# A change to a kernel

A Trainium2 kernel in Tile. Each change is traced through the code before it is run; then its result is given, and at the end why.

## The inputs

From the reference program:

~~~python
kernel_name = 'mk_hybrid_d1_jaxref_r8_c8e238'
~~~

The reference program's inputs, by name, type and shape:

~~~text
L0_attn_a_x: float32 [4, 512, 256]
L0_attn_a_W_Q: float32 [16, 256, 128]
L0_attn_a_W_K: float32 [16, 256, 128]
L0_attn_a_W_V: float32 [16, 256, 128]
L0_attn_a_W_O: float32 [16, 128, 256]
L0_attn_a_b_Q: float32 [16, 128]
L0_attn_a_b_K: float32 [16, 128]
L0_attn_a_b_V: float32 [16, 128]
L0_attn_a_b_O: float32 [256]
L0_attn_b_Wqa: float32 [256, 64]
L0_attn_b_Wqb: float32 [64, 3072]
L0_attn_b_Wkva: float32 [256, 128]
L0_attn_b_Wkvb: float32 [64, 4096]
L0_attn_b_Wout: float32 [2048, 256]
L0_ffn_conv_w: float32 [256, 2]
L0_ffn_Wq: float32 [256, 128]
L0_ffn_Wk: float32 [256, 128]
L0_ffn_Wv: float32 [256, 256]
L0_ffn_Wg: float32 [256, 256]
L0_ffn_router_w: float32 [16, 16, 2]
L0_ffn_Wout: float32 [256, 256]
~~~

## The kernel

This version passes the check below. Parts that the changes do not touch are left out, as marked.

~~~python
# ... lines 1 to 3 stand in the diff
import concourse.bass as bass
import concourse.tile as tile
from concourse import mybir
from concourse._compat import with_exitstack
from concourse.masks import make_causal_mask, make_identity
F32 = mybir.dt.float32
I32 = mybir.dt.int32
AF = mybir.ActivationFunctionType
ALU = mybir.AluOpType
# ... lines 13 to 15 left out
P = 128
B, S, D = 4, 512, 256
NT = S // P
DC = D // P
H = 16
DH = 128
RANK = 64
NOPE, ROPE, VDIM = 128, 64, 128
QHEAD = NOPE + ROPE
HDK, HDV = 8, 16
DK, DV = 128, 256
NIN = 2 * DK + 2 * DV + H
EPS = 1e-5
MASK = -1e30
@with_exitstack
def network(ctx: ExitStack, tc: tile.TileContext, ins: dict, out: bass.AP):
    nc = tc.nc
    const = ctx.enter_context(tc.tile_pool(name="const", bufs=1))
    xpool = ctx.enter_context(tc.tile_pool(name="x", bufs=1))
    xtpool = ctx.enter_context(tc.tile_pool(name="xT", bufs=4))
    lnpool = ctx.enter_context(tc.tile_pool(name="ln", bufs=2))
    gpool = ctx.enter_context(tc.tile_pool(name="g", bufs=1))
# ... lines 38 to 40 left out
    dram = ctx.enter_context(tc.tile_pool(name="dram", bufs=1, space=DRAM))
# ... lines 42 to 44 left out
    def ps_tp():
        return psum.tile([P, 512], F32, tag="tp", name="ps_tp", bufs=2)
# ... lines 47 to 56 left out
    for i in range(2):
        slots.update({f"wq{i}": S, f"wk{i}": S, f"wv{i}": 2 * S, f"wo{i}": 2 * S})
        slots.update({f"qT{i}": S, f"kT{i}": S, f"v{i}": 4 * S, f"probs{i}": 4 * S})
        slots.update({f"squares{i}": 5 * D, f"turned{i}": 5 * D})
    for i in range(4):
        slots[f"zT{i}"] = 2 * S
    def slot(tag, name, cols=None):
        return wpool.tile([P, slots[tag]], F32, tag=tag, name=name)[:, : cols or slots[tag]]
    def load_x(b):
        for t in range(NT):
# ... lines 67 to 72 left out
    minus_half = const.tile([P, 8], F32, name="minus_half")
    nc.gpsimd.memset(minus_half, -0.5)
    def new_xT():
        return xtpool.tile([P, DC, S], F32, tag="xT", name="xT")
    def run(job):
        for _ in job:
            pass
    class Lane:
        def __init__(self):
            self.jobs = []
        def add(self, *jobs):
            self.jobs.extend(jobs)
        def step(self):
            while self.jobs:
                try:
                    return next(self.jobs[0])
                except StopIteration:
                    self.jobs.pop(0)
    norms, work = Lane(), Lane()
    last_lane = [work]
    def beside(times=1):
        for _ in range(times):
# ... lines 95 to 116 stand in the diff
                xn, x[b][t], AF.Identity, bias=shift[:, t : t + 1], scale=rstd[:, t : t + 1]
            )
            return xn
        def transpose(t, xn):
            pt = ps_tp()
            for c in range(DC):
# ... lines 123 to 129 stand in the diff
            yield
            for i in range(2):
                transpose(t + i, normed[i])
            yield
        take(xT)
    Q = 32
    NQ = P // Q
    NB = NT * (NT + 1) // 2
    first_block = [k * NT - k * (k - 1) // 2 for k in range(NT)]
    def attention_full(events, prologue, prologue_end):
        HG = 4
        units = [(b, h) for b in range(B) for h in range(H)]
        n = len(units)
        wq, wk, wv, wo = {}, {}, {}, {}
        def load_pair(p, w):
            h = 2 * p % H
            name = "wq" if w is wq else "wk"
            w[p] = slot(f"{name}{p % 2}", name).rearrange("p (c n) -> p c n", c=DC)
            nc.sync.dma_start(w[p], ins["a_" + name][:, :, h * DH : (h + 2) * DH])
        def load_values(g):
            h = HG * g % H
            wv[g] = slot(f"wv{g % 2}", "wv").rearrange("p (c n) -> p c n", c=DC)
            nc.sync.dma_start(wv[g], ins["a_wv"][:, :, h * DH : (h + HG) * DH])
        def load_output(g):
            h = HG * g % H
            wo[g] = slot(f"wo{g % 2}", "wo").rearrange("p (h n) -> p h n", h=HG)
            nc.sync.dma_start(wo[g], ins["a_wo"][:, h : h + HG, :])
        load_values(0)
        load_pair(0, wq)
# ... lines 159 to 161 left out
        load_pair(1, wq)
        load_values(1)
        bo = slot("bo", "bo")
# ... lines 165 to 172 left out
        def keep(b):
            def take(xT):
                xTs[b] = xT
            return take
        def take_bias(b):
            def take():
# ... lines 179 to 183 left out
        values, queries, keys, probs, squares, turned, zTs = {}, {}, {}, {}, {}, {}, {}
# ... lines 185 to 198 left out
        def project(u, w):
            b, h = units[u]
            ps = ps_mm()
            for c in range(DC):
                nc.tensor.matmul(
                    ps,
                    lhsT=w[u // 2][:, c, (u % 2) * DH : (u % 2 + 1) * DH],
                    rhs=xTs[b][:, c, :],
                    start=(c == 0),
                    stop=(c == DC - 1),
                )
            if w is wq:
                queries[u] = slot(f"qT{u % 2}", "qT")
                nc.scalar.activation(
                    queries[u], ps, AF.Identity, bias=bq[:, h : h + 1], scale=scale
                )
            else:
                keys[u] = slot(f"kT{u % 2}", "kT")
                nc.vector.tensor_scalar(keys[u], ps, bias[:, 1, h : h + 1], None, ALU.add)
        def score(u, t):
            if t == 0:
                pr = slot(f"probs{u % 2}", "probs").rearrange("p (t k) -> p t k", t=NT)
                nmax = small.tile([P, 4], F32, tag="nmax", name="nmax")
                total = small.tile([P, 4], F32, tag="total", name="total")
                probs[u] = pr, nmax, total
            pr, nmax, total = probs[u]
            m = (t + 1) * P
            ps = ps_sc()
            nc.tensor.matmul(
                ps[:, :m],
                lhsT=queries[u][:, t * P : (t + 1) * P],
                rhs=keys[u][:, :m],
                start=True,
                stop=True,
            )
            nc.vector.tensor_tensor_reduce(
                ps[:, :m], ps[:, :m], mask[:, S - m :], -1.0, 3.0e38, ALU.add, ALU.min, nmax[:, t : t + 1]
            )
            nc.scalar.activation(
                pr[:, t, :m],
                ps[:, :m],
                AF.Exp,
                bias=nmax[:, t : t + 1],
                scale=-1.0,
                accum_out=total[:, t : t + 1],
            )
        def divide(u):
            pr, _, total = probs[u]
# ... lines 247 to 253 left out
        def turn(u, k):
            if k == 0:
                squares[u] = slot(f"squares{u % 2}", "squares")
            f, m = first_block[k], NT - k
            nc.vector.transpose(
                squares[u].rearrange("p (j n b) -> p n j b", j=NQ, b=Q)[:, f : f + m],
                probs[u][0][:, k:, k * P : (k + 1) * P].rearrange("p t (j b) -> p t j b", b=Q),
            )
        def carry(u):
# ... lines 263 to 266 left out
            rows = way.rearrange("(i q) (j n) -> j q i n", i=NQ, j=NQ)
# ... lines 268 to 271 left out
        def mix(u):
# ... lines 273 to 286 left out
            if u % 2 == 0:
                pair = slot(f"zT{u // 2 % 4}", "zT").rearrange(
# ... lines 289 to 294 left out
        def output(g, t):
            b = HG * g // H
            po = ps_mm()
            for i in range(HG):
                nc.tensor.matmul(
                    po[:, :D],
                    lhsT=zTs[HG * g + i][:, t].rearrange("p i b -> p (i b)"),
                    rhs=wo[g][:, i, :],
                    start=(i == 0),
                    stop=(i == HG - 1),
                )
            nc.vector.tensor_tensor(x[b][t], x[b][t], po[:, :D], ALU.add)
        groups = n // HG
        def load(i):
# ... lines 309 to 311 left out
            pair = (i + 3) // 2
# ... lines 313 to 371 left out
    HT = NT // 2
    gslots = dict(w0=HT * DV, w1=HT * DV, cx=DC * HT * P, q=HT * DK, gd=HT * (DV + H))
    gslots.update({f"kv{l}": HT * (DK + DV) for l in range(B)})
    def wide(tag, half, name=None, cols=None):
        tile_ = gpool.tile([P, gslots[tag]], F32, tag=f"{tag}_{half}", name=name or tag)
        return tile_[:, : cols or gslots[tag]]
    def gated_weights():
# ... lines 379 to 394 left out
        nc.gpsimd.affine_select(
            per_head, per_head, [[-P, DC], [HDV, H]], ALU.is_ge, 0.0, base=HDV - 1, channel_multiplier=-1
# ... lines 397 to 399 left out
        diff = gpool.tile([P, DC], F32, name="diff")
        nc.vector.tensor_tensor(diff, rw[:, :, 0], rw[:, :, 1], ALU.subtract)
        for c in range(DC):
            nc.vector.tensor_scalar(
                per_head[:, c, :], per_head[:, c, :], diff[:, c : c + 1], None, ALU.mult
# ... lines 405 to 424 left out
        yield
        mean = gpool.tile([P, DC, H], F32, name="mean")
        for c in range(DC):
            by_head = w_in[:, c, 2 * DK : 2 * DK + DV].rearrange("p (h d) -> p h d", d=HDV)
            nc.vector.tensor_reduce(mean[:, c, :], by_head, AX.X, ALU.add)
            nc.vector.tensor_scalar(mean[:, c, :], mean[:, c, :], 1.0 / HDV, None, ALU.mult)
            nc.vector.tensor_tensor(
                by_head, by_head, mean[:, c, :].unsqueeze(2).to_broadcast([P, H, HDV]), ALU.subtract
# ... lines 433 to 444 stand in the diff
            )
        yield
        if l:
            for c in range(DC):
                nc.vector.scalar_tensor_tensor(
# ... lines 450 to 464 stand in the diff
                    nc.tensor.matmul(
                        ps[:, : hi - lo],
                        lhsT=cx[:, c, i * P : (i + 1) * P],
                        rhs=w_in[:, c, lo:hi],
                        start=(c == 0),
                        stop=(c == DC - 1),
                    )
                if lo:
                    nc.scalar.copy(gd[:, i, :], ps[:, : DV + H])
                else:
                    nc.scalar.copy(q[:, i, :], ps[:, :DK])
                    nc.scalar.copy(kv[:, i, :], ps[:, DK:])
                yield
        gate, dl = gd[:, :, :DV], gd[:, :, DV:]
# ... lines 479 to 492 stand in the diff
                nc.gpsimd.tensor_tensor(tmp[dst], a_, b_, ALU.mult)
                if dst == 1:
                    yield
            yield
            nc.gpsimd.tensor_tensor(lo, tmp[0], tmp[1], ALU.subtract)
# ... lines 498 to 527 stand in the diff
            nc.vector.tensor_copy(count, e[:, 0])
        nc.vector.reciprocal(count, count)
        nc.vector.tensor_scalar(gap, gap, 1.0, HDK**-0.5 / 4, ALU.add, ALU.mult)
        nc.vector.tensor_tensor(gap, gap, count, ALU.mult)
        turn_q = rotate(q) if l else iter(())
        next(turn_q, None)
        yield
        nc.vector.scalar_tensor_tensor(gate, thg, 1.0, gate, ALU.add, ALU.mult)
# ... lines 536 to 564 stand in the diff
        if l:
            weigh(nc.gpsimd, part[1], 1)
        yield
        if l > 1:
            weigh(nc.gpsimd, part[2], 2)
        if l:
            nc.vector.tensor_tensor(o, o, part[1], ALU.add)
            yield
        if l > 2:
            weigh(nc.vector, part[1], 3)
            yield
        for m in range(2, l + 1):
# ... lines 577 to 591 stand in the diff
        )
        nc.gpsimd.tensor_tensor(o, o, gate, ALU.mult)
        yield
        for _ in range(3):
            nc.vector.tensor_tensor(square, root, root, ALU.mult)
# ... lines 597 to 607 stand in the diff
                )
        nc.scalar.copy(oT.rearrange("p t n -> p (t n)"), pt)
        yield
        for i, t in enumerate(tiles):
            po = ps_mm()
            for c in range(DC):
                nc.tensor.matmul(
                    po[:, :D],
                    lhsT=oT[:, i, c * P : (c + 1) * P],
# ... lines 617 to 620 left out
            nc.vector.tensor_tensor(x[l][t], x[l][t], po[:, :D], ALU.add)
            if after:
                after(l, t)
            yield
    def in_turn(*jobs):
        jobs = list(jobs)
        while jobs:
            for job in list(jobs):
                try:
                    next(job)
                    yield
                except StopIteration:
                    jobs.remove(job)
    OCT = H // 8
    lower, upper = slice(0, RANK), slice(RANK, P)
    tables = dram.tile([P, 3 * S], F32, name="tables")
    to_queries = dram.tile([P, OCT * S], F32, name="to_queries")
    to_output = [dram.tile([P, 4 * D], F32, name=f"to_output{o}") for o in range(OCT)]
    def lowrank_weights():
        cos, sin = wide("kv0", 0, "cos", S), wide("kv0", 1, "sin", S)
        wkv_flat = wide("kv1", 0, "wkv", S)
        wkv = wkv_flat.rearrange("p (c a i r) -> p c a i r", c=DC, a=2, i=2)
        pe = ins["b_wqpe"].rearrange("r i (o s p) d -> r i o s p d", s=2, p=4)
        wqT, wkT, wvT, queries, wq = [], [], [], [], []
# ... lines 645 to 653 left out
        places = [("kv1", 1), ("kv2", 0), ("kv2", 1), ("kv3", 0), ("kv3", 1), ("q", 0)]
        for i, place in enumerate(places):
            h0, h1 = 3 * i, min(H, 3 * i + 3)
            part = wide(*place, "wout", (h1 - h0) * D).rearrange("p (h d) -> p h d", d=D)
# ... lines 658 to 660 left out
        for i in range(2):
            nc.sync.dma_start(wkv[:, :, 0, i, :], ins["b_wkva"][:, :, :RANK])
            for block in range(2):
                for odd in range(2):
                    to = block * 32 + odd * 16
                    at = odd * 32 + block * 16
                    rows = slice(i * RANK + to, i * RANK + to + 16)
# ... lines 668 to 675 left out
        for o in range(OCT):
            for i in range(2):
                for block in range(2):
                    for odd in range(2):
                        to = block * 32 + odd * 16
                        at = odd * 32 + block * 16
# ... lines 682 to 694 left out
            nc.scalar.copy(wq[o][lower], ps[lower, :].rearrange("r (s p k) -> r p s k", s=2, p=4))
            yield
        for i, part in enumerate((cos, sin, wkv_flat)):
            nc.sync.dma_start(tables[:, i * S : (i + 1) * S], part)
        yield
        for o in range(OCT):
            nc.sync.dma_start(to_queries[:, o * S : (o + 1) * S], queries[o])
        yield
        outs = []
        for q in range(H // 4):
            outs.append(wide(f"w{q // 2}", q % 2, "wvo"))
            ps = ps_mm()
            for j in range(2):
                for i, half in enumerate((lower, upper)):
                    h = 4 * q + 2 * i + j
                    nc.tensor.matmul(
                        ps[half, j * D : (j + 1) * D],
# ... lines 712 to 716 left out
            nc.scalar.copy(outs[q], ps)
            yield
        for q in range(H // 4):
            nc.sync.dma_start(to_output[q // 2][:, q % 2 * S : (q % 2 + 1) * S], outs[q])
        yield
    def attention_lowrank(xTs, events):
        scale = 1.0 / math.sqrt(QHEAD)
        partner = [(i + 16) % 32 for i in range(32)]
# ... lines 725 to 744 stand in the diff
            lw["wkv"] = wkv.rearrange("p (c a i r) -> p c a i r", c=DC, a=2, i=2)
        def load_last():
            lw["wvo"] = []
            for o in range(OCT):
                part = slot(f"wo{o}", "wvo")
                nc.sync.dma_start(part, to_output[o])
                lw["wvo"].append(part.rearrange("p (i d) -> p i d", i=4))
        def buffers():
            mask = lw["mask"] = slot("mask", "mask_b")
            nc.gpsimd.memset(mask[:, : S - 32], 0.0)
            for h in range(4):
                nc.gpsimd.tensor_copy(mask[h * 32 : (h + 1) * 32, S - 32 :], causal[:32, :32])
            lw["probs"] = {}
            lw["probsT"] = {}
        def split(tag, k):
            flat = slot(tag, f"probsT{k}")
            lw["probsT"][k] = flat[:, : 2 * S].rearrange("p (b q) -> p b q", b=2)
            return flat[:, 2 * S :]
        def probs_of(t, parts):
            m = (t + 1) * P
            lw["probs"][t] = [part[:, i : i + m] for part in parts for i in range(0, part.shape[-1], m)]
            for i in range(3):
                nc.gpsimd.memset(lw["probs"][t][i][:, t * P + (i + 1) * 32 :], 0.0)
# ... lines 768 to 775 stand in the diff
            nc.scalar.copy(first[lower], rank[lower])
            nc.scalar.copy(second[upper], rank[upper])
            def rest():
                nc.vector.stream_shuffle(t2, t2, partner)
                nc.gpsimd.tensor_tensor(second[lower], t1[lower], t2[lower], ALU.add)
                nc.gpsimd.tensor_tensor(first[upper], t1[upper], t2[upper], ALU.add)
            return rest
        def compress_queries(b):
            qas[b] = slot("wk0", "qa")
            ps = ps_mm()
            for c in range(DC):
                nc.tensor.matmul(
                    ps,
                    lhsT=lw["wqa"][:, c].rearrange("p i r -> p (i r)"),
                    rhs=xTs[b][:, c, :],
                    start=(c == 0),
                    stop=(c == DC - 1),
                )
            nc.scalar.activation(qas[b], ps, AF.Copy, scale=scale)
        def compress_keys(b):
            pk = [ps_mm() for _ in range(2)]
            for i in range(2):
                for c in range(DC):
                    nc.tensor.matmul(
                        pk[i],
                        lhsT=lw["wkv"][:, c, i].rearrange("p i r -> p (i r)"),
# ... lines 802 to 805 left out
            keys[b] = [slot(f"{tag}{b % 2}", f"kTb{s}") for s, tag in enumerate(("qT", "kT"))]
            rotated(*(k.rearrange("p (i q) -> p i q", q=32) for k in keys[b]), pk)()
        def compress_values(b):
            vals[b] = rests[b % 2].rearrange("p (t r) -> p t r", t=NT)
            pc = ps_mm()
            for t in range(NT):
                for c in range(DC):
                    nc.tensor.matmul(
                        pc[:, t * RANK : (t + 1) * RANK],
                        lhsT=xTs[b][:, c, t * P : (t + 1) * P],
                        rhs=lw["wkv"][:, c, 0, 0, :],
                        start=(c == 0),
                        stop=(c == DC - 1),
                    )
            nc.vector.tensor_copy(vals[b], pc[:, : NT * RANK].rearrange("p (t r) -> p t r", r=RANK))
        def project(b, o, p):
# ... lines 822 to 828 stand in the diff
                nc.tensor.matmul(
                    ps,
                    lhsT=lw["wq"][half, o, p].rearrange("r s k -> r (s k)"),
                    rhs=qas[b][half, :],
                    start=True,
                    stop=True,
                )
            q = queries[b, o]
            return rotated(q[0][:, :, p, :], q[1][:, :, p, :], pq)
        sums, rests = {}, {}
        def score(u, i):
            b, o, s, t = units[u]
            q, kT, probs = queries[b, o][s], keys[b][s], lw["probs"][t]
            if i == 0:
                nmax = small.tile([P, 4], F32, tag="nmax", name="nmax")
                total = small.tile([P, 4], F32, tag="total", name="total")
                sums[u] = nmax, total
            nmax, total = sums[u]
            m = t * P + (i + 1) * 32
            ps = ps_sc()[:, :m]
            nc.tensor.matmul(
                ps,
                lhsT=q[:, m // 32 - 1].rearrange("p h q -> p (h q)"),
                rhs=kT[:, :m],
                start=True,
                stop=True,
            )
            nc.vector.tensor_tensor_reduce(
                ps, ps, lw["mask"][:, S - m :], -1.0, 3.0e38, ALU.add, ALU.min, nmax[:, i : i + 1]
            )
            nc.scalar.activation(
                probs[i][:, :m],
                ps,
                AF.Exp,
                bias=nmax[:, i : i + 1],
                scale=-1.0,
                accum_out=total[:, i : i + 1],
            )
        def divide(u):
            t = units[u][3]
            probs = lw["probs"][t]
            inv = small.tile([P, 4], F32, tag="inv", name="inv")
            nc.vector.reciprocal(inv, sums.pop(u)[1])
            for i in range(4):
                m = t * P + (i + 1) * 32
                nc.gpsimd.tensor_scalar(
                    probs[i][:, :m], probs[i][:, :m], inv[:, i : i + 1], 1.0, ALU.mult, ALU.mult
                )
        def turn(u, k):
            t = units[u][3]
            pt = ps_tp()
            for i in range(4):
                nc.tensor.transpose(
                    pt.rearrange("p (h i q) -> p h i q", h=4, i=4)[:, :, i, :],
                    lw["probs"][t][i][:, k * P : (k + 1) * P],
                    ident,
                )
            to = lw["probsT"][k][:, t % 2, :]
            if k == 1 and t > 1:
# ... lines 888 to 894 stand in the diff
            if k == 0:
                open_bank.append(ps_pz())
            pz = open_bank[-1]
            first = 0 if k < t else 1
            for i in range(2):
                nc.tensor.matmul(
                    pz[i * RANK : (i + 1) * RANK, first * 256 :],
                    lhsT=vals[b][:, k, :],
                    rhs=lw["probsT"][k][:, first:, i * 256 : (i + 1) * 256],
                    start=(k == 0),
# ... lines 905 to 923 stand in the diff
                )
            nc.vector.tensor_tensor(x[b][t], x[b][t], po[:, :D], ALU.add)
        def prologue(i):
# ... lines 927 to 992 stand in the diff
    def keep_lowrank(b):
        def take(xT):
            lowrank_in[b] = xT
        return take
    def finished(layer, l):
        complete.add((layer, l))
        if layer == 0 and l > 1:
            norms.add(norm(l, keep_lowrank(l)))
        return
        yield
    def then_gated(layer, l, after=None):
# ... lines 1004 to 1014 stand in the diff
        if b and b < B and h == 6:
            norms.add(norm(b - 1, then_gated(0, b - 1)))
        if (b, h) == (B - 1, 0):
            assert (0, 0) in complete
            norms.add(norm(0, keep_lowrank(0)))
    def during_lowrank(u, b, jb):
        if u == 0:
            assert (0, 1) in complete
# ... lines 1023 to 1038 stand in the diff
    j = np.arange(ROPE // 2, dtype=f)
    theta = f(10000.0) ** (f(-2.0) * j / f(ROPE))
    ang = (np.arange(S, dtype=f)[None, :] * theta[:, None].astype(f)).astype(f)
    c, s = np.cos(ang).astype(f), np.sin(ang).astype(f)
    cos = np.concatenate([np.ones((RANK, S), f), c, c])
    sin = np.concatenate([np.zeros((RANK, S), f), -s, s])
    inv = f(1.0) / f(10000.0) ** (np.arange(0, HDK, 2, dtype=f) / f(HDK))
    ang = (np.arange(1, B, dtype=f)[:, None] * inv[None, :].astype(f)).astype(f)
    rot = np.stack([np.cos(ang), np.sin(ang)]).astype(f)
    return {"c_cos": cos, "c_sin": sin, "c_rot": rot}
def _layout(inp):
    def rows(w):
# ... lines 1051 to 1053 left out
    def heads(w):
        return w.transpose(1, 0, 2).reshape(D, H * DH)
    wqb = a("L0_attn_b_Wqb").reshape(RANK, H, QHEAD)
# ... lines 1057 to 1061 left out
    qpe = wqb[:, :, NOPE:]
    wv = a("L0_ffn_Wv")
    laid = {
        "x": a("L0_attn_a_x"),
        "a_wq": rows(heads(a("L0_attn_a_W_Q"))),
        "a_wk": rows(heads(a("L0_attn_a_W_K"))),
        "a_wv": rows(heads(a("L0_attn_a_W_V"))),
# ... lines 1069 to 1071 left out
        "b_wqa": rows(a("L0_attn_b_Wqa")),
        "b_wkva": rows(np.concatenate([wkva[:, :RANK], pe[:, straight], pe[:, swapped]], axis=1)),
# ... lines 1074 to 1102 left out
~~~

## The check

Each version is built for the chip and then run in the instruction-level simulator with its race detector on. The run must end, and the outputs must be finite and agree with the reference within bounds. A version can fail by a data race, a semaphore race, a deadlock, NaN or inf, wrong values, a read of memory that it has not written, or a refusal by the build. The simulator fills memory that was never written with NaN and refuses most reads of bytes that still belong to an earlier tile. Tile gives a tile its slot at its first write; tiles of one tag take their slots in the order in which the code first writes them, while other ready work may be reordered; a deadlock over slots is found when the kernel is built.

## Change 1, to the kernel above

~~~diff
--- before.py
+++ after.py
@@ -1,3 +1,4 @@
+import itertools
 import math
 from contextlib import ExitStack
 import numpy as np
@@ -95,22 +96,23 @@
             lanes = [norms, work] if last_lane[0] is work else [work, norms]
             last_lane[0] = lanes[0] if lanes[0].jobs else lanes[1]
             last_lane[0].step()
-    def norm(b, take, extra=None):
+    def norm(b, take, extra=None, tiles=range(NT), xT=None):
         stats = lnpool.tile([P, NT, 6], F32, name="stats")
         mv = lnpool.tile([P, NT, 2], F32, name="mv")
-        for t in range(NT):
+        for t in tiles:
             nc.vector.bn_stats(stats[:, t, :], x[b][t])
             nc.vector.bn_aggr(mv[:, t, :], stats[:, t, :])
             yield
         rstd = lnpool.tile([P, NT], F32, name="rstd")
-        nc.gpsimd.tensor_scalar(rstd, mv[:, :, 1], EPS, None, ALU.add)
-        nc.gpsimd.tensor_tensor(rstd, rstd, minus_half[:, :NT], ALU.pow)
         shift = lnpool.tile([P, NT], F32, name="shift")
-        nc.gpsimd.tensor_tensor(shift, mv[:, :, 0], rstd, ALU.mult)
-        nc.gpsimd.tensor_scalar(shift, shift, -1.0, 1.0, ALU.mult, ALU.mult)
-        yield
-        yield
-        xT = new_xT()
+        some = slice(tiles[0], tiles[-1] + 1)
+        nc.gpsimd.tensor_scalar(rstd[:, some], mv[:, some, 1], EPS, None, ALU.add)
+        nc.gpsimd.tensor_tensor(rstd[:, some], rstd[:, some], minus_half[:, some], ALU.pow)
+        nc.gpsimd.tensor_tensor(shift[:, some], mv[:, some, 0], rstd[:, some], ALU.mult)
+        nc.gpsimd.tensor_scalar(shift[:, some], shift[:, some], -1.0, 1.0, ALU.mult, ALU.mult)
+        yield
+        yield
+        xT = xT or new_xT()
         def normalise(t):
             xn = lnpool.tile([P, D], F32, name="xn")
             nc.scalar.activation(
@@ -123,7 +125,7 @@
                 nc.tensor.transpose(pt[:, c * P : (c + 1) * P], xn[:, c * P : (c + 1) * P], ident)
             copy = nc.scalar.copy if t % 2 else nc.vector.tensor_copy
             copy(xT[:, :, t * P : (t + 1) * P], pt[:, : DC * P].rearrange("p (c s) -> p c s", c=DC))
-        for t in range(0, NT, 2):
+        for t in tiles[::2]:
             normed = [normalise(t), normalise(t + 1)]
             if extra and t + 2 == NT:
                 extra()
@@ -433,12 +435,16 @@
             )
             yield
     history = {}
-    def gated(layer, l, xT, xT_before, half, after):
-        tiles = range(half * HT, (half + 1) * HT)
-        rows = slice(half * HT * P, (half + 1) * HT * P)
+    def gated(layer, l, xT, xT_before, tiles, half, after):
+        nt, place = len(tiles), tiles[0] // HT
+        rows = slice(tiles[0] * P, (tiles[-1] + 1) * P)
+        first = tiles[0] % HT
+        def past(m):
+            kv, r = history[layer, m, place]
+            return kv[:, first : first + nt, :], r[:, first * H : (first + nt) * H]
         def little(name, cols, tag=None):
-            return gpool.tile([P, cols], F32, tag=f"{tag or name}_{half}", name=name)
-        cx = wide("cx", half).rearrange("p (c s) -> p c s", c=DC)
+            return gpool.tile([P, HT * H], F32, tag=f"{tag or name}_{half}", name=name)[:, :cols]
+        cx = wide("cx", half, "cx", DC * nt * P).rearrange("p (c s) -> p c s", c=DC)
         for c in range(DC):
             nc.gpsimd.tensor_scalar(
                 cx[:, c, :], xT[:, c, rows], conv[:, c, 1:2], 1.0, ALU.mult, ALU.mult
@@ -450,15 +456,15 @@
                     cx[:, c, :], xT_before[:, c, rows], conv[:, c, 0:1], cx[:, c, :], ALU.mult, ALU.add
                 )
             yield
-        th = wide("w0", half, "th").rearrange("p (c s) -> p c s", c=DC)
+        th = wide("w0", half, "th", DC * nt * P).rearrange("p (c s) -> p c s", c=DC)
         nc.scalar.activation(th, cx, AF.Tanh, scale=0.5)
         yield
         nc.vector.scalar_tensor_tensor(cx, th, 1.0, cx, ALU.add, ALU.mult)
         yield
-        q = wide("q", half).rearrange("p (t k) -> p t k", t=HT)
-        kv = wide(f"kv{l}", half, "kv").rearrange("p (t k) -> p t k", t=HT)
-        gd = wide("gd", half).rearrange("p (t k) -> p t k", t=HT)
-        for i in range(HT):
+        q = wide("q", half, "q", nt * DK).rearrange("p (t k) -> p t k", t=nt)
+        kv = wide(f"kv{l}", half, "kv", nt * (DK + DV)).rearrange("p (t k) -> p t k", t=nt)
+        gd = wide("gd", half, "gd", nt * (DV + H)).rearrange("p (t k) -> p t k", t=nt)
+        for i in range(nt):
             for lo, hi in ((0, 512), (512, NIN)):
                 ps = ps_mm()
                 for c in range(DC):
@@ -479,14 +485,14 @@
         turn_tmp = wide("cx", half, "turn")
         def rotate(a):
             qk = a.rearrange("p t (a f j) -> p t a f j", f=2, j=HDK // 2)
-            part = [P, HT, H, HDK // 2]
+            part = [P, nt, H, HDK // 2]
             lo, hi = qk[:, :, :, 0, :], qk[:, :, :, 1, :]
             cos, sin = (
                 rot[:, i, l - 1, :].unsqueeze(1).unsqueeze(1).to_broadcast(part) for i in range(2)
             )
-            size = HT * H * HDK // 2
+            size = nt * H * HDK // 2
             tmp = [
-                turn_tmp[:, i * size : (i + 1) * size].rearrange("p (t a j) -> p t a j", t=HT, a=H)
+                turn_tmp[:, i * size : (i + 1) * size].rearrange("p (t a j) -> p t a j", t=nt, a=H)
                 for i in range(4)
             ]
             for dst, a_, b_ in ((0, lo, cos), (1, hi, sin), (2, hi, cos), (3, lo, sin)):
@@ -498,30 +504,31 @@
             nc.gpsimd.tensor_tensor(hi, tmp[2], tmp[3], ALU.add)
             yield
         turn_k = rotate(kv[:, :, :DK]) if l else iter(())
-        thq = wide("w0", half, "thq", HT * DK).rearrange("p (t k) -> p t k", t=HT)
-        thg = wide("w1", half, "thg").rearrange("p (t v) -> p t v", t=HT)
+        thq = wide("w0", half, "thq", nt * DK).rearrange("p (t k) -> p t k", t=nt)
+        thg = wide("w1", half, "thg", nt * DV).rearrange("p (t v) -> p t v", t=nt)
         nc.scalar.activation(thq, q, AF.Tanh, scale=0.5)
-        r = little("r", HT * H, f"r{l}")
-        by_tile = [r[:, i * H : (i + 1) * H] for i in range(HT)]
-        nc.vector.tensor_scalar(r.rearrange("p (t h) -> p t h", t=HT), dl, -(2.0**-25), None, ALU.is_ge)
-        history[layer, l, half] = kv, r
-        gap = little("gap", HT * H)
+        r = little("r", nt * H, f"r{l}")
+        by_tile = [r[:, i * H : (i + 1) * H] for i in range(nt)]
+        nc.vector.tensor_scalar(r.rearrange("p (t h) -> p t h", t=nt), dl, -(2.0**-25), None, ALU.is_ge)
+        if nt == HT:
+            history[layer, l, place] = kv, r
+        gap = little("gap", nt * H)
         nc.vector.scalar_tensor_tensor(
-            gap.rearrange("p (t h) -> p t h", t=HT), dl, -1.0, dl, ALU.mult, ALU.max
+            gap.rearrange("p (t h) -> p t h", t=nt), dl, -1.0, dl, ALU.mult, ALU.max
         )
         next(turn_k, None)
         yield
         nc.scalar.activation(thg, gate, AF.Tanh, scale=0.5)
-        e = gpool.tile([P, B, HT * H], F32, tag=f"e_{half}", name="e")
+        e = gpool.tile([P, B, HT * H], F32, tag=f"e_{half}", name="e")[:, :, : nt * H]
         for m in range(l + 1):
-            nc.vector.tensor_tensor(e[:, m], r, history[layer, m, half][1], ALU.is_equal)
+            nc.vector.tensor_tensor(e[:, m], r, r if m == l else past(m)[1], ALU.is_equal)
         next(turn_k, None)
         yield
         nc.vector.scalar_tensor_tensor(q, thq, 1.0, q, ALU.add, ALU.mult)
         nc.scalar.activation(gap, gap, AF.Tanh, scale=0.5)
         next(turn_k, None)
         yield
-        count = little("count", HT * H)
+        count = little("count", nt * H)
         if l:
             nc.vector.tensor_reduce(count, e[:, : l + 1].rearrange("p m h -> p h m"), AX.X, ALU.add)
         else:
@@ -536,29 +543,29 @@
         next(turn_q, None)
         yield
         nc.vector.tensor_tensor(
-            e[:, : l + 1], e[:, : l + 1], gap.unsqueeze(1).to_broadcast([P, l + 1, HT * H]), ALU.mult
+            e[:, : l + 1], e[:, : l + 1], gap.unsqueeze(1).to_broadcast([P, l + 1, nt * H]), ALU.mult
         )
         next(turn_q, None)
         yield
-        a = gpool.tile([P, B, HT * H], F32, tag=f"a_{half}", name="a")
-        prod = wide("w0", half, "prod").rearrange("p (i t k) -> p i t k", i=2, t=HT)
+        a = gpool.tile([P, B, HT * H], F32, tag=f"a_{half}", name="a")[:, :, : nt * H]
+        prod = wide("w0", half, "prod", 2 * nt * DK).rearrange("p (i t k) -> p i t k", i=2, t=nt)
         for m in range(l + 1):
-            nc.vector.tensor_tensor(prod[:, m % 2], q, history[layer, m, half][0][:, :, :DK], ALU.mult)
+            nc.vector.tensor_tensor(prod[:, m % 2], q, (kv if m == l else past(m)[0])[:, :, :DK], ALU.mult)
             nc.vector.tensor_reduce(
                 a[:, m], prod[:, m % 2].rearrange("p t (h d) -> p (t h) d", d=HDK), AX.X, ALU.add
             )
             yield
         nc.vector.tensor_tensor(a[:, : l + 1], a[:, : l + 1], e[:, : l + 1], ALU.mult)
         yield
-        o = wide("cx", half, "o").rearrange("p (t v) -> p t v", t=HT)
+        o = wide("cx", half, "o", nt * DV).rearrange("p (t v) -> p t v", t=nt)
         part = [o] + [
-            wide(f"w{i}", half, "part").rearrange("p (t v) -> p t v", t=HT) for i in range(min(l, 2))
+            wide(f"w{i}", half, "part", nt * DV).rearrange("p (t v) -> p t v", t=nt) for i in range(min(l, 2))
         ]
         def weigh(engine, to, m):
             engine.tensor_tensor(
                 to.rearrange("p t (h d) -> p t h d", d=HDV),
-                history[layer, m, half][0][:, :, DK:].rearrange("p t (h d) -> p t h d", d=HDV),
-                a[:, m].rearrange("p (t h) -> p t h", t=HT).unsqueeze(3).to_broadcast([P, HT, H, HDV]),
+                (kv if m == l else past(m)[0])[:, :, DK:].rearrange("p t (h d) -> p t h d", d=HDV),
+                a[:, m].rearrange("p (t h) -> p t h", t=nt).unsqueeze(3).to_broadcast([P, nt, H, HDV]),
                 ALU.mult,
             )
         weigh(nc.vector, o, 0)
@@ -577,15 +584,15 @@
             nc.vector.tensor_tensor(o, o, part[(m - 1) % 2 + 1], ALU.add)
             yield
         og = o.rearrange("p t (h d) -> p (t h) d", d=HDV)
-        sq = wide("w0", half, "sq").rearrange("p (n d) -> p n d", d=HDV)
+        sq = wide("w0", half, "sq", nt * DV).rearrange("p (n d) -> p n d", d=HDV)
         nc.scalar.activation(sq, og, AF.Square)
         yield
-        var = little("var", HT * H)
+        var = little("var", nt * H)
         nc.vector.tensor_reduce(var, sq, AX.X, ALU.add)
         nc.vector.tensor_scalar(var, var, 1.0 / HDV, EPS, ALU.mult, ALU.add)
         yield
-        half_var, root = little("half_var", HT * H, "gap"), little("root", HT * H)
-        square = little("square", HT * H, "count")
+        half_var, root = little("half_var", nt * H, "gap"), little("root", nt * H)
+        square = little("square", nt * H, "count")
         nc.vector.tensor_scalar(half_var, var, -0.5, None, ALU.mult)
         nc.vector.tensor_scalar(
             root.bitcast(I32), var.bitcast(I32), -0.5, float(0x5F3759DF), ALU.mult, ALU.add
@@ -597,11 +604,11 @@
             nc.vector.tensor_tensor(square, square, half_var, ALU.mult)
             nc.vector.scalar_tensor_tensor(root, square, 1.5, root, ALU.add, ALU.mult)
             yield
-        nc.vector.tensor_tensor(og, og, root.unsqueeze(2).to_broadcast([P, HT * H, HDV]), ALU.mult)
-        yield
-        oT = wide("w1", half, "oT").rearrange("p (t n) -> p t n", t=HT)
-        pt = ps_tp()
-        for i in range(HT):
+        nc.vector.tensor_tensor(og, og, root.unsqueeze(2).to_broadcast([P, nt * H, HDV]), ALU.mult)
+        yield
+        oT = wide("w1", half, "oT", nt * DV).rearrange("p (t n) -> p t n", t=nt)
+        pt = ps_tp()[:, : nt * DC * P]
+        for i in range(nt):
             for c in range(DC):
                 nc.tensor.transpose(
                     pt[:, (i * DC + c) * P : (i * DC + c + 1) * P], o[:, i, c * P : (c + 1) * P], ident
@@ -725,20 +732,23 @@
         lw, qas, keys, vals, queries = {}, {}, {}, {}, {}
         octets = [(b, o) for b in range(B) for o in range(OCT)]
         units = [(b, o, s, t) for b, o in octets for s in range(2) for t in range(NT)]
+        units.sort(key=lambda unit: (unit[0], unit[0] == B - 1 and unit[3] // 2))
         n, per_batch = len(units), OCT * 8
         def load_first():
             wqa = slot("bo", "wqa").rearrange("p (c i r) -> p c i r", c=DC, i=2)
             for i in range(2):
                 nc.sync.dma_start(wqa[:, :, i, :], ins["b_wqa"])
             lw["wqa"] = wqa
-        def load_tables():
-            angles, wq = slot("wv1", "angles"), slot("wv0", "wqb")
+        def load_queries():
+            wq = slot("wv0", "wqb")
+            nc.sync.dma_start(wq, to_queries)
+            lw["wq"] = wq.rearrange("r (o p s k) -> r o p s k", o=OCT, p=4, s=2)
+        def load_angles():
+            angles = slot("wv1", "angles")
             nc.sync.dma_start(angles, tables[:, : 2 * S])
-            nc.sync.dma_start(wq, to_queries)
             lw["cos"], lw["sin"] = (
                 angles[:, i * S : (i + 1) * S].rearrange("p (i q) -> p i q", q=32) for i in range(2)
             )
-            lw["wq"] = wq.rearrange("r (o p s k) -> r o p s k", o=OCT, p=4, s=2)
         def load_keys():
             wkv = slot("wq1", "wkv")
             nc.sync.dma_start(wkv, tables[:, 2 * S :])
@@ -768,8 +778,8 @@
         def rotated(first, second, ps):
             rank, straight = (p.rearrange("p (i q) -> p i q", q=32) for p in ps)
             t1, t2 = (
-                slot(tag, "turns").rearrange("p (i q) -> p i q", q=32)
-                for tag in ("wq0", "wk1")
+                slot(tag, "turns", S).rearrange("p (i q) -> p i q", q=32)
+                for tag in ("wq0", lw["turn"])
             )
             nc.vector.tensor_tensor(t1, straight, lw["cos"], ALU.mult)
             nc.vector.tensor_tensor(t2, straight, lw["sin"], ALU.mult)
@@ -822,7 +832,7 @@
             if p == 0:
                 queries[b, o] = [
                     slot(tag, f"qTb{s}").rearrange("p (i h q) -> p i h q", h=4, q=32)
-                    for s, tag in enumerate((("probs0", "queries")[o % 2], f"v{o % 2}"))
+                    for s, tag in enumerate((("queries", "probs0")[o % 2], f"v{o % 2}"))
                 ]
             pq = [ps_mm() for _ in range(2)]
             for ps, half in zip(pq, (lower, upper)):
@@ -888,7 +898,7 @@
                 nc.vector.tensor_copy(to, pt)
             else:
                 nc.scalar.copy(to, pt)
-        quads = {}
+        quads, turns = {}, itertools.count()
         open_bank = []
         def values(u, k):
             b, o, s, t = units[u]
@@ -905,19 +915,17 @@
                     stop=(k == t),
                 )
             if k == t:
-                if t == 1:
-                    quads[b, o, s] = slot(f"zT{1 + u // NT % 3}", "zTb").rearrange(
-                        "p (t n) -> p t n", t=NT
+                if s == 0:
+                    quads[b, o, t // 2] = slot(f"zT{1 + next(turns) % 3}", "zTb").rearrange(
+                        "p (s n) -> p s n", s=2
                     )
-                nc.vector.tensor_copy(
-                    quads[b, o, s][:, t - 1 : t + 1, :].rearrange("p b n -> p (b n)"), open_bank.pop()
-                )
+                nc.vector.tensor_copy(quads[b, o, t // 2][:, s, :], open_bank.pop())
         def output(b, o, t):
             po = ps_mm()
             for i in range(4):
                 nc.tensor.matmul(
                     po[:, :D],
-                    lhsT=quads[b, o, i // 2][:, t, (i % 2) * P : (i % 2 + 1) * P],
+                    lhsT=quads[b, o, t // 2][:, i // 2, t % 2 * D + i % 2 * P :][:, :P],
                     rhs=lw["wvo"][o][:, i, :],
                     start=(i == 0),
                     stop=(i == 3),
@@ -927,66 +935,94 @@
             stage = i - H * B
             if i == H * (B - 1):
                 load_first()
+            elif stage == -4:
+                load_queries()
             elif stage == -3:
-                load_tables()
+                load_angles()
+                compress_queries(0)
             elif stage == -2:
+                lw["turn"] = "probs_2"
+                project(0, 0, 0)()
+            elif stage == -1:
                 load_keys()
-                compress_queries(0)
+                project(0, 0, 2)()
+            elif stage == 0:
+                project(0, 0, 3)()
+                buffers()
+                probs_of(0, [split(f"squares{k}", k) for k in range(2)])
+                probs_of(3, [slot("probs1", "probs3")])
+        def prologue_end(i):
+            stage = i - H * B
+            if stage == -2:
+                project(0, 0, 1)()
             elif stage == -1:
                 compress_keys(0)
-                project(0, 0, 0)()
-            elif stage == 0:
-                buffers()
-                halves = [split(f"squares{k}", k) for k in range(2)]
-                project(0, 0, 2)()
-                probs_of(0, halves)
-                probs_of(2, [slot("probs_2", "probs2")])
-                probs_of(3, [slot("probs1", "probs3")])
-        def prologue_end(i):
-            if i - H * B in (-1, 0):
-                project(0, 0, 3 + 2 * (i - H * B))()
-        pair_at = {(1, 0): 0, (3, 1): 1, (5, 0): 2, (6, 1): 3}
-        output_at = {(1, 1): 0, (1, 3): 1, (3, 0): 2, (3, 3): 3}
-        compress_at = {(7, 3): compress_queries, (10, 3): compress_keys, (11, 3): compress_values}
-        beside_at = ((0, 1, 0, 1), (1, 1, 1, 1), (1, 1, 1, 1), (1, 2, 1, 2))
+        first, turns_of, plan = ([[[] for _ in range(4)] for _ in range(n + 2)] for _ in range(3))
+        def at(u, i, what, *args):
+            plan[u][i].append((what, args))
+        for u, (b, o, s, t) in enumerate(units):
+            for k in range(t + 1):
+                if b < B - 1:
+                    turns_of[u + 2][k].append((turn, (u, k)))
+                elif t < 2:
+                    first[u + 2][0].append((turn, (u, k)))
+                else:
+                    j, i = ((1, 2), (1, 3), (2, 0), (2, 0))[k]
+                    first[u + j][i].append((turn, (u, k)))
+                if t % 2:
+                    j, i = (3, k) if b < B - 1 else (2, 1) if t < 2 else (2, (0, 0, 1, 2)[k])
+                    first[u + j][i].append((values, (u, k)))
+        def project_at(u, i, *pair):
+            at(u, i, lambda: later.append(project(*pair)))
+        for q, (b, o) in enumerate(octets):
+            u = 8 * q
+            if q + 1 < len(octets):
+                places = ((0, 1), (1, 2), (2, 1), (3, 0)) if q + 2 == len(octets) else ((1, 0), (3, 1), (5, 0), (6, 1))
+                for p, (j, i) in enumerate(places):
+                    project_at(u + j, i, *octets[q + 1], p)
+            if b + 1 < B:
+                places = (9, 1), (9, 3), (11, 0), (11, 3)
+            elif o == 0:
+                places = (7, 1), (7, 3), (14, 1), (14, 3)
+            else:
+                places = (1, 2), (1, 3), (9, 2), (9, 3)
+            for t, (j, i) in enumerate(places):
+                at(u + j, i, output, b, o, t)
+            if o == 0 and b + 1 < B:
+                for what, j in ((compress_queries, 7), (compress_keys, 10), (compress_values, 11)):
+                    at(u + j, 3, what, b + 1)
+        beside_at = ((1, 1, 0, 1), (1, 1, 1, 1), (1, 2, 1, 1), (1, 2, 2, 2))
+        later = []
         def loop(former):
-            later = []
-            for u in range(n + 3):
-                octet, j = divmod(u, 8)
+            for u in range(n + 2):
                 b, jb = divmod(u, per_batch)
                 if u in (1, 2):
                     former(n + u)
                     if u == 1:
+                        lw["turn"] = "wk1"
                         probs_of(1, [slot("zT0", "probs1")])
+                        probs_of(2, [slot("probs_2", "probs2")])
                         rests.update(enumerate(split(f"turned{k}", 2 + k) for k in range(2)))
                         compress_values(0)
                     else:
                         load_last()
                 events(u, b, jb)
                 for i in range(4):
-                    if u > 2 and i <= units[u - 3][3] and units[u - 3][3] % 2:
-                        values(u - 3, i)
+                    for what, args in sorted(first[u][i], key=lambda entry: entry[0] is turn):
+                        what(*args)
                     if u < n:
                         score(u, i)
-                    if 1 < u < n + 2 and i <= units[u - 2][3]:
-                        turn(u - 2, i)
+                    for what, args in turns_of[u][i]:
+                        what(*args)
                     if i == 0 and 0 < u <= n:
                         divide(u - 1)
                     if later:
                         later.pop()()
-                    if octet + 1 < len(octets) and (j, i) in pair_at:
-                        later.append(project(*octets[octet + 1], pair_at[j, i]))
-                    if u < n and octet and (j, i) in output_at:
-                        output(*octets[octet - 1], output_at[j, i])
-                    if u == n + 2 and not i:
-                        output(*octets[-1], 0)
-                        output(*octets[-1], 1)
-                    if b + 1 < B and (jb, i) in compress_at:
-                        compress_at[jb, i](b + 1)
-                    beside(beside_at[j % NT][i] * (1 if b < B - 1 else 2))
-            output(*octets[-1], 2)
-            output(*octets[-1], 3)
+                    for what, args in plan[u][i]:
+                        what(*args)
+                    beside(beside_at[units[u][3]][i] if b < B - 1 else 3 if jb > 7 else 2)
         return prologue, prologue_end, loop
+    HALVES = [range(HT), range(HT, NT)]
     gated_in = [{}, {}]
     lowrank_in = {}
     complete = set()
@@ -1004,11 +1040,17 @@
         def take(xT):
             gated_in[layer][l] = xT
             halves = [
-                gated(layer, l, xT, gated_in[layer].get(l - 1), half, after)
+                gated(layer, l, xT, gated_in[layer].get(l - 1), HALVES[half], half, after)
                 for half in range(2)
             ]
             work.add(in_turn(*halves), finished(layer, l))
         return take
+    def last_half(xT):
+        gated_in[1][B - 1] = xT
+        work.add(gated(1, B - 1, xT, gated_in[1][B - 2], HALVES[0], 0, store))
+    def last_quarters(xT):
+        jobs = [gated(1, B - 1, xT, gated_in[1][B - 2], [t], t % 2, store) for t in HALVES[1]]
+        work.add(in_turn(*jobs))
     def during_full(i, b, h):
         if (b, h) == (0, 1):
             work.add(gated_weights(), lowrank_weights())
@@ -1023,16 +1065,18 @@
             norms.add(norm(1, keep_lowrank(1)))
         if u == 3:
             norms.add(norm(B - 1, then_gated(0, B - 1)))
-        if b and jb == 4:
+        if (b, jb) == (B - 1, 10):
+            norms.add(norm(B - 1, last_half, tiles=HALVES[0]))
+        if 0 < b < B and jb == 4:
             norms.add(norm(b - 1, then_gated(1, b - 1, store)))
     def store(b, t):
         nc.sync.dma_start(out[b, t * P : (t + 1) * P, :], x[b][t])
     prologue, prologue_end, loop = attention_lowrank(lowrank_in, during_lowrank)
     loop(attention_full(during_full, prologue, prologue_end))
+    while norms.jobs:
+        beside()
+    norms.add(norm(B - 1, last_quarters, tiles=HALVES[1], xT=gated_in[1][B - 1]))
     while norms.jobs or work.jobs:
-        beside()
-    run(norm(B - 1, then_gated(1, B - 1, store)))
-    while work.jobs:
         beside()
 def _constants():
     f = np.float32
~~~

### Trace

1. Hunks in the diff's order.
 - `import itertools`.
 - `norm` gains `tiles` and `xT`; it slices `rstd`, `shift`, `mv` by `some`.
 - `gated` takes `tiles`; `nt`, `place`, `first`, `past` replace fixed HT views in gpool tags.
 - `units.sort` reorders batch 3; `load_tables` is split over wv0 and wv1.
 - `rotated` takes its second tag from `lw["turn"]`.
 - The "queries" and "probs0" parity swaps; `quads` is keyed by tile pair over zT1..zT3.
 - Prologue stages move one or two earlier; `first`, `turns_of`, `plan` tables drive `loop`.
 - `last_half` and `last_quarters` split the last gated batch.

2. `norm`. With `tiles=range(2,4)`, `some` is 2:4. `bn_aggr` writes `mv[:, 2:4]`, and `rstd[:, some]` and `shift[:, some]` read only those. `normalise(t)` takes columns 2 and 3. `tiles[::2]` gives 2 alone. No unwritten column is read. `xT or new_xT()` needs a tile object to be truthy; the class is not printed, so a small doubt stays.

3. Batch 3 order. H=16 and OCT=2 give 64 units, 16 per batch. Units 48..55 are (o0,s0,t0),(o0,s0,t1),(o0,s1,t0),(o0,s1,t1), then the same for o1; 56..63 repeat this with t 2 and 3. Tables have 66 rows; the largest index is 63+2 or 56+9 = 65. In bounds. `units[u][3]` is evaluated only for b<3.

4. Can a turn overwrite `probsT` before `values` reads it? Unit 47: `values(47,k)` sits at row 50, i=k; `turn(48,0)` is at row 50, i=0. The sort key puts turns last, so `values(47,0)` goes first. `turn(49,*)` is at row 51 i=0, after 50 i=1. Unit 55: turns at 57 i=0, values at 57 i=1, and `turn(56,0)` at 57 i=2. Unit 57: turns at 58 i=2, i=3 and twice at 59 i=0; values at 59 i=0, 0, 1, 2. `turn(58,0)` is at 59 i=2, `turn(58,2)` at 60 i=0. Each read precedes its overwrite. Last, unit 63: turns 2 and 3 at 65 i=0, values 2 and 3 at 65 i=1 and i=2.

5. Is `probs[t]` rescored too soon, or turned before `divide`? `divide(56)` is at 57 i=0, `turn(56,0)` at 57 i=2. `turn(56,2)` is in `first[58][0]`, ahead of `score(58,0)`, which writes the same t=2 buffers. `turn(48,0)` in `first[50][0]` precedes `score(50,0)`. Unit 53 is turned at 55 i=0 before `score(55,0)`. Ordered everywhere tried.

6. `pz` accumulation. One bank opens at k==0 and pops at k==t: 50 i=0..3, then 51 i=1, then 53 i=1. No two units' groups are open together. k==t still writes only the second 256 columns, where an earlier k had started the bank.

7. `quads`. 2·S=1024 columns give [s=2, 512]. Within a bank, columns are (t%2)·256 + head·128, so `t % 2 * D + i % 2 * P` with D=256 names the right block and `i // 2` the right s. Slots: batches 0 to 2 allocate 12, so batch 3 gets zT1 (51), zT2 (55), zT3 (59), zT1 (63). The zT1 tile of row 51 is last read by outputs at 55. The one before it, count 9, is (2,0,1), read last at 43. Count 10 is read at 49, count 11 at 51. Free in time.

8. Outputs. Batch 3 o0: t0 at 55 i=1 after values at 51 and 53; t2 at 62 i=1 after 61 i=2. o1: t0 at 57 i=2 after values at 57 i=1; t2 at 65 i=2, and `plan` runs after `first` in that step. For other batches t2 at 8q+11 i=0 follows values at 8q+10 i=3.

9. Projections. `queries[3,1]` is projected at 48 i=1, 49 i=2, 50 i=1, 51 i=0; the last `rest` pops at 51 i=1, ahead of `score(52,0)`. The slot's prior tenant, octet (2,1), was last scored at 47. `queries[3,0]` is projected from 41 on, after octet (2,0) ends at 39.

10. Prologue order. `lw["wq"]` at stage -4, angles and `compress_queries(0)` at -3, `project(0,0,0)` at -2: each name is set before use. `load_keys` at -1 precedes `compress_keys(0)` in `prologue_end(-1)`. `probs_2` serves as "turns" through stage 0; `lw["turn"]` becomes "wk1" at u==1 before the first planned projection, and `probs_of(2, ...)` then writes probs_2 ahead of `score(2,0)`.

11. Do earlier stages seize live slots of `attention_full`? That loop's body is left out. The old code wrote wq1 at i=62 and wk1 at i=63, the slots of units 62 and 63; by period two, wk0 at 61 and wq0 at 62 are equally finished. Old `v1` was retaken at u=1 after `former(n+1)`, so `mix(63)` ends by 65 and `mix(59)` by 61; v0 at 62 is free. wv0 at 60 belongs to group 14, whose values serve units 56..59. "queries" and "probs_2" show no printed use there. `lowrank_in[0]` is requested at i=48 and now needed at 61; the pacing is not printed, but the margin is thirteen units.

12. `gated` with nt=1. Quarter t=3: half 1, place 1, first 1; `past(m)` takes `kv[:, 1:2, :]` and r columns 16:32 of `history[1, m, 1]`, kept in kv0..kv2 and r0..r2 with suffix _1. The quarters write only kv3 and r3, so the history survives. `history` is not set for quarters, and m==l uses `kv` and `r` directly. Sizes: prod 2·1·128=256, turn 4·64=256, `pt` 256, `e[:, :, :16]`; all within their 512- or 32-column tiles. For nt=2 they equal the old sizes. `root.bitcast(I32)` now acts on a column slice of equal-width elements.

13. Last-batch order. `last_half`'s norm is added at u=58, after outputs of tiles 0 and 1 end at 57. The norms lane is first-in first-out, so `gated_in[1][2]` (added at 52, outputs done at 51) is set first. `while norms.jobs` drains before `xT=gated_in[1][B - 1]` is evaluated. The quarters queue behind `last_half` in `work`, and the norm for tiles 2 and 3 follows row 65. All four tiles reach `store`.

14. xT slots. The last tiles, in an order not traced here, are l3, g10, g11, g12, g13 for four slots; g13 can take l3's, last read at 43 by `compress_values(3)`. The second half writes g13 again without a new tile, so no slot cycle appears.

15. Weighing: nothing traced fails. The riskiest new access is `turn(56,0)` over `probsT[0]` while unit 55's sums need it, closed by `(2, 1) if t < 2` placing those values one step earlier. Residual doubt lies in tile truthiness, slice `bitcast` and the unseen full-attention pacing. The forecast is a pass.

Verdict before the run: it passes the check (chance of passing: 82 in 100).

### Result

The version passed the check. It also gave the right result on a Trainium2 chip.

## Why change 1 passed

A near version read memory that it had not written, or went out of bounds:

~~~text
RuntimeError: Attempt to read data for sbuf tensor zTb_10380 (id: 1508) accessed memory that's potentially conflicting with
  - zTb_9382 (line 65, id: 1383)
~~~

From that version to this one (the hunks that bear on the fault; 2 others are left out):

~~~diff
--- before.py
+++ after.py
@@ -958,7 +958,19 @@
             elif stage == -1:
                 compress_keys(0)
-        plan = [[[] for _ in range(4)] for _ in range(n + 3)]
+        first, turns_of, plan = ([[[] for _ in range(4)] for _ in range(n + 2)] for _ in range(3))
         def at(u, i, what, *args):
             plan[u][i].append((what, args))
+        for u, (b, o, s, t) in enumerate(units):
+            for k in range(t + 1):
+                if b < B - 1:
+                    turns_of[u + 2][k].append((turn, (u, k)))
+                elif t < 2:
+                    first[u + 2][0].append((turn, (u, k)))
+                else:
+                    j, i = ((1, 2), (1, 3), (2, 0), (2, 0))[k]
+                    first[u + j][i].append((turn, (u, k)))
+                if t % 2:
+                    j, i = (3, k) if b < B - 1 else (2, 1) if t < 2 else (2, (0, 0, 1, 2)[k])
+                    first[u + j][i].append((values, (u, k)))
         def project_at(u, i, *pair):
             at(u, i, lambda: later.append(project(*pair)))
@@ -972,7 +984,7 @@
                 places = (9, 1), (9, 3), (11, 0), (11, 3)
             elif o == 0:
-                places = (7, 1), (7, 3), (15, 1), (15, 3)
+                places = (7, 1), (7, 3), (14, 1), (14, 3)
             else:
-                places = (2, 2), (2, 3), (10, 0), (10, 1)
+                places = (1, 2), (1, 3), (9, 2), (9, 3)
             for t, (j, i) in enumerate(places):
                 at(u + j, i, output, b, o, t)
@@ -997,15 +1009,10 @@
                 events(u, b, jb)
                 for i in range(4):
-                    ks = [i] if b < B - 1 else [2 * i, 2 * i + 1]
-                    for k in ks:
-                        if u > 2 and k <= units[u - 3][3] and units[u - 3][3] % 2:
-                            values(u - 3, k)
-                    if b < B - 1:
+                    for what, args in sorted(first[u][i], key=lambda entry: entry[0] is turn):
+                        what(*args)
+                    if u < n:
                         score(u, i)
-                    for k in ks:
-                        if 1 < u < n + 2 and k <= units[u - 2][3]:
-                            turn(u - 2, k)
-                    if B - 1 == b:
-                        score(u, i)
+                    for what, args in turns_of[u][i]:
+                        what(*args)
                     if i == 0 and 0 < u <= n:
                         divide(u - 1)
~~~

The place most easily broken is the last `output` call but one, `output(3, 1, 2)` in batch 3, octet 1. `quads[3, 1, 1]` is first written by unit 61 (s=0); its s=1 half is filled only when unit 63 reaches `if k == t`, at k=3. `output(3, 1, 2)` reads both halves through `i // 2`.

Here `(2, (0, 0, 1, 2)[k])` puts `values(63, 3)` at row 65, i=2. `places` gives (9, 2), so with q=7 the output is also at row 65, i=2. The loop runs `first[u][i]` before `plan[u][i]`, so the half is written before it is read, with no step to spare.

The near version ran `values(u - 3, k)` with `ks = [2 * i, 2 * i + 1]`, so k=3 of unit 63 came at row 66, i=1, while `(10, 0)` put `output(3, 1, 2)` at row 66, i=0. The s=1 half was unwritten and still held an earlier tile of that slot. Counting `next(turns)`, this is allocation 15 in zT1, after allocation 12, `quads[3, 0, 0]`. The message names two zTb tiles without saying which; in the printed lines of the near version every other `output` comes after its values, so the pair is this one. The rule is the checker's: most reads of bytes that still belong to an earlier tile are refused, and this matmul's is one of them. The order comes from the code.

The trace in hindsight. Step 1 is wrong that "Prologue stages move one or two earlier": `load_keys` moves one stage later, from -2 to -1, `load_angles` stays at -3, and nothing moves two earlier; step 10 has the right stages, so the forecast did not suffer. No other false step was found. Step 8 decided it: "t2 at 65 i=2, and `plan` runs after `first` in that step" sets that output after `values(63, 3)`, the order the near version lacked. Step 7's recount also holds: rows 51, 55, 59, 63 and zT1, zT2, zT3, zT1.

Step 15 named `turn(56,0)` over `probsT[0]` as the riskiest access. That order holds, but the near version failed at `output(3, 1, 2)` instead.

The pass shows that `xT or new_xT()`, doubted in step 2, does no harm here, and it settles the doubt about `root.bitcast(I32)` on a slice. Step 11 rested on left-out lines of the full attention. Step 14 did not trace the lane pacing behind the order of "l3, g10"; the pass shows only that no slot deadlock arose.

To carry over. When the producer and the consumer of a tile are scheduled from separate tables, check the last trip: every half of the tile must be written at an earlier step, or earlier within the same step, than the first read that covers it.
